# A change to a kernel

A Trainium2 kernel in raw Bass. Each change is traced through the code before it is run; then its result is given, and at the end why.

## The inputs

The reference program's inputs, by name, type and shape:

~~~text
x: float32 [8, 256, 128]
ctx_512: float32 [8, 64, 64]
g_xattn: float32 [1]
g_ffn: float32 [1]
L0_xattn_Wk: float32 [128, 128]
L0_xattn_bk: float32 [128]
L0_xattn_Wq: float32 [128, 128]
L0_xattn_bq: float32 [128]
L0_xattn_Wv: float32 [128, 128]
L0_xattn_bv: float32 [128]
L0_xattn_Wck: float32 [64, 128]
L0_xattn_bck: float32 [128]
L0_xattn_Wcq: float32 [128, 128]
L0_xattn_bcq: float32 [128]
L0_xattn_Wcv: float32 [64, 128]
L0_xattn_bcv: float32 [128]
L0_xattn_Wp: float32 [128, 128]
L0_xattn_bp: float32 [128]
L0_ffn_Wr: float32 [128, 8]
L0_ffn_br: float32 [8]
L0_ffn_ln_g: float32 [128]
L0_ffn_ln_b: float32 [128]
L0_ffn_W1: float32 [8, 128, 512]
L0_ffn_b1: float32 [8, 512]
L0_ffn_W2: float32 [8, 512, 128]
L0_ffn_b2: float32 [8, 128]
~~~

## The kernel

This version passes the check below. Parts that the changes do not touch are left out, as marked.

~~~python
from contextlib import ExitStack
import concourse.bass as bass
from concourse import mybir
ALU = mybir.AluOpType
ACT = mybir.ActivationFunctionType
AX_X = mybir.AxisListType.X
F32 = mybir.dt.float32
BF16 = mybir.dt.bfloat16
I32 = mybir.dt.int32
U32 = mybir.dt.uint32
P = 128
B = 8
T = 256
TC = 64
C = 128
H = 16
D = C // H
NP = H // 2
NT = B * T // P
E = 8
F = 512
FC = F // P
SCALE = float(D) ** -0.5
EPS = 1e-5
NEG = -1e30
R = 2 * D
NS = 2
SHIFT = 3 * R
QROWS, KROWS = 4 * R, 3 * R
QRUNS = [(0, 0, 4 * R), (4 * R, 0, 2 * R), (6 * R, 0, R)]
KRUNS = [(0, 0, 3 * R), (4 * R, R, 2 * R), (6 * R, 2 * R, R)]
XW = 2 * C + 2
DEAD = 1 << 20
RING = 3
VW = 48
NBLK = NT + E - 1
STRIDE = B * T + P
NSLOT = E * STRIDE + P
U = 6
NRT = 16
def build(nc, a, out):
    nchunk = 4
    CT = 4
    with ExitStack() as ctx:
        def sb(name, shape, dt=F32):
            return ctx.enter_context(nc.sbuf_tensor(name, shape, dt))
        def sem(name):
            return ctx.enter_context(nc.semaphore(name))
        def buf(b):
            return int(isinstance(b, int) and b == B - 2)
        def dram(name, shape, dt):
            return nc.dram_tensor(name, shape, dt, kind="Internal").ap()
        ps_all = ctx.enter_context(nc.psum_tensor("ps_all", [P, 8 * 512], F32))
        def pb(i, n=1):
            return ps_all[:, 512 * i:512 * (i + n)]
        q_scr = dram("q_scr", [B, 2, QROWS, NP * T], BF16)
        k_scr = dram("k_scr", [B, KROWS, NP * T], BF16)
        kc_scr = dram("kc_scr", [KROWS, NP * B * TC], BF16)
        m_scr = dram("m_scr", [2 * B, NS, 32, P], BF16)
        xs_scr = dram("xs_scr", [NSLOT, XW], F32)
        x_sb = sb("x_sb", [P, NT, C])
        rcd = sb("rcd", [P, 2, 2, XW])
        v_all = sb("v_all", [P, NT, C])
        vc_all = sb("vc_all", [P, B, C])
        K = sb("K", [P, RING, NP, 2, T], BF16)
        K0 = sb("K0", [P, NP * T], BF16)
        QQ = sb("QQ", [P, RING, 2, NP, T], BF16)
        Kc = sb("Kc", [P, NP * B, 2, TC], BF16)
        probs = sb("probs", [P, NP, 1024])
        Vz = sb("Vz", [P, 2, 2, H // 2, VW])
        Vcz = sb("Vcz", [P, 2, NP // 2, 32])
        ident = sb("ident", [P, P])
        ident_bf = sb("ident_bf", [P, P], BF16)
        causal = sb("causal", [P, P], BF16)
        before = sb("before", [P, P], BF16)
        ones_bf = sb("ones_bf", [P, P], BF16)
        half_neg = sb("half_neg", [P, 2 * NT])
        eps2 = sb("eps2", [P, 2])
        wpack = sb("wpack", [P, 5 * C + E])
        w_q = wpack[:, 0:3 * C].rearrange("p (j c) -> p j c", j=3)
        w_v = wpack[:, 3 * C:4 * C]
        w_p = wpack[:, 4 * C:5 * C]
        w_r = wpack[:, 5 * C:5 * C + E]
        cpack = sb("cpack", [TC, 2 * C])
        w_ck, w_cv = cpack[:, 0:C], cpack[:, C:2 * C]
        cols = sb("cols", [P, 12])
        b_col = cols[:, 0:4]
        bv_col = cols[:, 4:6]
        ln_g, ln_b = cols[:, 6:7], cols[:, 7:8]
        own_rows = cols[:, 8:10]
        one_rows = cols[:, 10:12]
        rpack = sb("rpack", [P, C + E + 2])
        bp_bc = rpack[:, 0:C]
        br_bc = rpack[:, C:C + E]
        gate_x = rpack[:, C + E:C + E + 2]
        bvs = sb("bvs", [P, 1])
        bvs_w = sb("bvs_w", [P, P])
        att_bias = sb("att_bias", [P, C])
        tanh_g = sb("tanh_g", [P, 2])
        ctx_sb = sb("ctx_sb", [P, 4, TC])
        ctxT = sb("ctxT", [TC, B * TC])
        ctxT2 = sb("ctxT2", [TC, B, 2, TC])
        st6 = sb("st6", [P, NT, 6])
        mv = sb("mv", [P, NT, 2])
        rstd = sb("rstd", [P, NT])
        xh = sb("xh", [P, 2, CT, C])
        xT = sb("xT", [P, 2, CT * P])
        flat = probs[:].rearrange("p n q -> p (n q)")
        full = flat[:, 0:1536].rearrange("p (j t) -> p j t", j=3)
        rest = flat[:, 1536:3072].rearrange("p (j t) -> p j t", j=3)
        piece = [flat[:, 3072 + 2304 * i:5376 + 2304 * i].bitcast(BF16).rearrange("p (j i t) -> p j i t", j=3, i=3)
                 for i in range(2)]
        kflat = K[:].rearrange("p r n h t -> p (r n h t)").bitcast(F32)
        cfull = kflat[:, 2048:2560]
        cpiece = kflat[:, 2560:3328].bitcast(BF16).rearrange("p (i t) -> p i t", i=3)
        zrows = kflat[:, 0:NP * T // 2].bitcast(BF16)
        Kc0 = kflat[:, 4096:6144].bitcast(BF16)
        top = sb("top", [P, NP // 2, 16])
        M = sb("M", [P, P])
        shift = sb("shift", [32, NS, P], BF16)
        o_sb = sb("o_sb", [P, 512])
        rec = sb("rec", [P, 32])
        yn = sb("yn", [P, 2, 2, 64])
        y_sb = sb("y_sb", [P, 2, C])
        yT = sb("yT", [P, T])
        xb = sb("xb", [P, 2, C])
        w1 = sb("w1", [P, E, F])
        w2 = sb("w2", [P, E, FC, C])
        b1_bc = kflat[:, 0:E * F].rearrange("p (e f) -> p e f", e=E)
        b2_bc = kflat[:, E * F:E * F + E * C].rearrange("p (e c) -> p e c", e=E)
        zrow = sb("zrow", [P, XW])
        iota_i = sb("iota_i", [P, 32], I32)
        iota = sb("iota", [P, 32])
        st6z = sb("st6z", [P, 2, 6])
        mvz = sb("mvz", [P, 2, 2])
        rs = sb("rs", [P, 4, 2])
        z = sb("z", [P, 2, C])
        zT = sb("zT", [P, T])
        logit = sb("logit", [P, 2, E])
        top1 = sb("top1", [P, 2])
        last = sb("last", [P, 2])
        work = sb("work", [P, 2, E])
        ties = sb("ties", [P, 2, E])
        onehot = sb("onehot", [P, 2, E], BF16)
        gate = sb("gate", [P, 2])
        desc = sb("desc", [P, E])
        tok_i = sb("tok_i", [P, 2], I32)
        tok = sb("tok", [P, 2])
        region_i = sb("region_i", [P, E], I32)
        region = sb("region", [P, E])
        fill = sb("fill", [P, E])
        fill_i = sb("fill_i", [P, E], I32)
        pos = sb("pos", [P, 2, E])
        slot_f = sb("slot_f", [P, 2])
        slot = sb("slot", [P, 2, 2], I32)
        count = sb("count", [P, E])
        iota_p = sb("iota_p", [P, 32])
        over = sb("over", [P, E, NT])
        nblk = sb("nblk", [P, E])
        nb = [sb("nb_a", [P, E]), sb("nb_b", [P, E])]
        jump = sb("jump", [P, E])
        passed = sb("passed", [P, NBLK, E])
        own_f = sb("own_f", [P, NBLK])
        owner = sb("owner", [P, NBLK], I32)
        row_f = sb("row_f", [P, NBLK])
        row_i = sb("row_i", [P, NBLK], I32)
        at = [0]
        def part(width, n):
            found = [flat[:, at[0] + width * i:at[0] + width * i + width] for i in range(n)]
            at[0] += width * n
            return found
        xnT = part(P, 2)
        hid = part(F, 2)
        hidT = part(F, 2)
        yb = part(C, 2)
        yg = part(C + 1, U)
        rx = part(XW, U)
        s_stand_sp = sem("sp_wait_stands_alone")
        s_stand_pool = sem("pool_wait_stands_alone")
        s_stand_dve = sem("dve_wait_stands_alone")
        s_w = sem("weights_loaded")
        s_x = [sem(f"x_loaded_{c}") for c in range(4)]
        s_cst = sem("constants_made")
        s_zero = sem("operands_zeroed")
        s_init = sem("scratch_rows_written")
        s_tanh = sem("tanh_done")
        s_wp = sem("wp_scaled")
        s_bvs = sem("value_bias_summed")
        s_bmm = sem("bias_product_done")
        s_abias = sem("attention_bias_done")
        s_ctxT = sem("context_transposed")
        s_ctxs = sem("context_copied")
        s_kcps = sem("context_keys_projected")
        s_kcf = sem("context_keys_full")
        s_kcp = sem("context_pieces_step")
        s_kcw = sem("context_pieces_written")
        s_kcl = sem("context_keys_loaded")
        s_vcps = sem("context_values_projected")
        s_vc = sem("context_values_copied")
        s_st = sem("stats_step")
        s_rstd = sem("rstd_done")
        s_xh = sem("xhat_done")
        s_xTp = sem("xhat_transposed")
        s_xT = sem("xT_copied")
        s_pr = sem("projections_done")
        s_full = sem("projections_copied")
        s_v = sem("values_copied")
        s_pw = [sem(f"pieces_written_{c}") for c in range(4)]
        s_p1 = sem("first_piece_done")
        s_p2 = sem("rest_done")
        s_p2b = sem("second_piece_done")
        s_p3 = sem("third_piece_done")
        s_kcpad = sem("context_keys_padded")
        s_ldq = sem("queries_loaded")
        s_ldk = sem("keys_loaded")
        s_pad = sem("keys_padded")
        s_s = sem("scores_ready")
        s_red = sem("scores_reduced")
        s_m = sem("maxima_step")
        s_mt = sem("maxima_transposed")
        s_n1 = sem("shift1_done")
        s_n2 = sem("shift2_done")
        s_mw = sem("shift_written")
        s_mr = sem("shift_rows_loaded")
        s_stt = sem("scoresT_ready")
        s_exp = sem("exp_done")
        s_sel = sem("probs_masked")
        s_vz = sem("v_blocks_ready")
        s_vcz = sem("vc_blocks_ready")
        s_pv = sem("pv_done")
        s_osb = sem("o_copied")
        s_ot = sem("o_transposed")
        s_rec = sem("reciprocal_done")
        s_yn = sem("heads_normalised")
        s_y = sem("y_summed")
        s_yt = sem("y_transposed")
        s_yts = sem("yT_copied")
        s_xb = sem("x_plus_bias")
        s_att = sem("attention_projected")
        s_x1 = sem("x1_done")
        s_ew = sem("expert_weights_loaded")
        s_eb = sem("expert_biases_loaded")
        s_xsz = sem("slots_zeroed")
        s_io = sem("iota_made")
        s_zst = sem("ffn_stats_step")
        s_zr = sem("ffn_rstd_step")
        s_z = sem("z_done")
        s_zTp = sem("z_transposed")
        s_zT = sem("zT_copied")
        s_lgp = sem("logits_projected")
        s_lg = sem("logits_done")
        s_xn = sem("expert_input_done")
        s_rt = sem("routing_step")
        s_ge = sem("gate_exp_done")
        s_rkp = sem("ranks_counted")
        s_slot = sem("slots_done")
        s_sc = [sem("tokens_scattered"), sem("tokens_scattered_b")]
        s_xc = sem("x1_copied_to_records")
        s_pre = sem("routing_constants_made")
        s_dead = sem("dead_slots_written")
        s_rx = [sem(f"block_loaded_{i}") for i in range(U)]
        s_gT = sem("block_transposed")
        s_gTc = sem("block_copied")
        s_h = sem("hidden_projected")
        s_hc = sem("hidden_biased")
        s_hT = sem("hidden_transposed")
        s_hTc = sem("hidden_activated")
        s_yp = sem("expert_output_projected")
        s_yc = sem("expert_output_biased")
        s_yw = [sem(f"output_written_{i}") for i in range(U)]
        s_yb = sem("expert_output_biased_b")
        def score_banks(hf, j):
            if isinstance(hf, int) and hf < 3:
                g = 4 * hf + j
                if g < 4:
                    return ((6, 7), (0, 5))[g % 2], g - 2 if g >= 2 else None
                return ((2, 3), (4, 5), (0, 1))[g % 3], 3 if g < 7 else g - 3
            return (0, 1), 4 * hf + j - 1
        block = ctx.enter_context(nc.Block())
        weights = [(wpack[:], a["wpack"]), (cpack[:], a["cpack"]), (cols[:], a["cols"]),
                   (rpack[:], a["rpack"].partition_broadcast(P)),
                   (ctx_sb[:], a["ctx"].rearrange("(t p) c -> p t c", p=P))]
        NLD = 3
        def dead_slots(eng, experts):
            eng.wait_ge(s_slot, 1)
            for e in experts:
                row = eng.value_load(fill_i[0:1, e:e + 1], min_val=0, max_val=E * STRIDE)
                eng.dma_start(xs_scr[bass.ds(row, P)], zrow[:]).then_inc(s_dead, 16)
        @block.sync
        def _(sp):
            for c in range(nchunk):
                sp.dma_start(x_sb[:, CT * c:CT * c + CT, :],
                             a["x"][CT * P * c:CT * P * (c + 1)].rearrange("(t p) c -> p t c", p=P)).then_inc(s_x[c], 16)
                if c == 0:
                    for dst, src in weights:
                        sp.dma_start(dst, src).then_inc(s_w, 16)
            for dst, src in ((w1[:], a["w1"].rearrange("e p f -> p e f")),
                             (w2[:], a["w2"].rearrange("e (k p) c -> p e k c", p=P))):
                sp.dma_start(dst, src).then_inc(s_ew, 16)
            sp.wait_ge(s_zero, 1)
            for ty in range(2):
                sp.dma_start(q_scr[:, ty, SHIFT:QROWS, :].rearrange("b r t -> r b t"),
                             zrows[0:R].unsqueeze(1).to_broadcast([R, B, NP * T])).then_inc(s_init, 16)
            def write_context_keys():
                sp.wait_ge(s_kcp, 4)
                sp.dma_start(kc_scr.rearrange("(i r) (n t) -> (r n) i t", i=3, n=NP), cpiece).then_inc(s_kcw, 16)
            def load_context_keys():
                sp.wait_ge(s_kcw, 16)
                for run in KRUNS:
                    sp.dma_start(Kc0[run[0]:run[0] + run[2]], kc_scr[run[1]:run[1] + run[2]]).then_inc(s_kcl, 16)
            def write_pieces(c):
                for j in range(3):
                    sp.wait_ge(s_p3, 3 * c + j + 1)
                    for bb in range(2):
                        b = 2 * c + bb
                        dst = k_scr[b] if j == 1 else q_scr[b, j // 2, 0:SHIFT]
                        sp.dma_start(dst.rearrange("(i r) (n t) -> (r n) i t", i=3, n=NP),
                                     piece[c % 2][:, j, :, bb * T:(bb + 1) * T]).then_inc(s_pw[c], 16)
            def load(b):
                if not isinstance(b, int) or b >= 1:
                    sp.wait_ge(s_ldq, 16 * NLD * b)
                    sp.sem_inc(s_stand_sp, 1)
                    sp.wait_ge(s_ldk, 16 * NLD * b)
                    sp.sem_inc(s_stand_sp, 1)
                if not isinstance(b, int) or b >= 1:
                    sp.wait_ge(s_pad, 2 * b)
                    sp.sem_inc(s_stand_sp, 1)
                for run in KRUNS:
                    sp.dma_start(K0[run[0]:run[0] + run[2], :],
                                 k_scr[bass.ds(b, 1), run[1]:run[1] + run[2]].rearrange("o r t -> r (o t)")
                                 ).then_inc(s_ldk, 16)
                for run in QRUNS:
                    sp.dma_start(QQ[run[0]:run[0] + run[2], bass.ds(b % RING, 1)].rearrange("r o y n t -> r (o y) (n t)"),
                                 q_scr[bass.ds(b, 1), :, run[1]:run[1] + run[2], :]
                                 .rearrange("o y r t -> r (o y) t")).then_inc(s_ldq, 16)
            def shifts(hf, b, half):
                sp.wait_ge(s_n2, hf + 1)
                sp.sem_inc(s_stand_sp, 1)
                sp.dma_start(m_scr[bass.ds(hf, 1)].rearrange("o i r q -> r (o i) q"), shift[:]).then_inc(s_mw, 16)
                sp.wait_ge(s_mw, 16 * (hf + 1))
                sp.sem_inc(s_stand_sp, 1)
                sp.dma_start(QQ[SHIFT:SHIFT + 2 * NS, bass.ds(b % RING, 1), :, 4 * half:4 * half + 4, :]
                             .rearrange("i o y n t -> i (o y) (n t)"),
                             m_scr[bass.ds(hf, 1)].rearrange("o i (h y r) q -> (o i h) y (r q)", h=2, y=2)
                             ).then_inc(s_mr, 16)
                sp.wait_ge(s_mr, 16 * (hf + 1))
                sp.sem_inc(s_stand_sp, 1)
            write_pieces(0)
            write_context_keys()
            sp.wait_ge(s_init, 32)
            sp.wait_ge(s_zero, 4)
            sp.wait_ge(s_pw[0], 16 * 6)
            load(0)
            load_context_keys()
            write_pieces(1)
            write_pieces(2)
            sp.wait_ge(s_zero, 12)
            load(1)
            write_pieces(3)
            for c in range(1, nchunk):
                sp.wait_ge(s_pw[c], 16 * 6)
            load(2)
            sp.wait_ge(s_io, 4)
            sp.dma_start(xs_scr[E * STRIDE:NSLOT], zrow[:]).then_inc(s_xsz, 16)
            shifts(0, 0, 0)
            shifts(1, 0, 1)
            def body(b, ld, m0, m1):
                if ld:
                    sp.wait_ge(s_stt, 8 * b)
                    sp.sem_inc(s_stand_sp, 1)
                    load(b + 2)
                if m0:
                    shifts(2 * b + 2, b + 1, 0)
                if m1:
                    shifts(2 * b + 3, b + 1, 1)
            body(0, False, True, True)
            with sp.Fori(1, 6) as b:
                body(b, True, True, True)
            body(6, False, True, True)
            sp.wait_ge(s_stt, 8 * B)
            sp.dma_start(kflat[:, 0:E * (F + C)], a["bpack"].partition_broadcast(P)).then_inc(s_eb, 16)
            dead_slots(sp, range(E // 2))
            def load_block(j, v):
                if not isinstance(j, int) or j >= U:
                    sp.wait_ge(s_yc, 2 * (j - U) + 2)
                    sp.sem_inc(s_stand_sp, 1)
                row = sp.value_load(row_i[0:1, bass.ds(j, 1)], min_val=0, max_val=E * STRIDE)
                sp.dma_start(rx[v], xs_scr[bass.ds(row, P)]).then_inc(s_rx[v], 16)
            sp.wait_ge(s_slot, 2)
            sp.wait_ge(s_sc[0], 32 * (B - 1))
            sp.wait_ge(s_sc[1], 32)
            sp.wait_ge(s_dead, 16 * E)
            sp.wait_ge(s_xsz, 16)
            for n in range(U):
                load_block(n, n)
            with sp.Fori(1, NBLK // U) as i:
                for n in range(U):
                    load_block(U * i + n, n)
            for j in range(NBLK - NBLK % U, NBLK):
                load_block(j, j % U)
        @block.gpsimd
        def _(pool):
            pool.memset(ident[:], 0.0).then_inc(s_cst, 1)
            pool.memset(causal[:], 0.0).then_inc(s_cst, 1)
            pool.memset(before[:], 1.0).then_inc(s_cst, 1)
            pool.memset(half_neg[:], -0.5).then_inc(s_cst, 1)
            pool.memset(ones_bf[:], 1.0).then_inc(s_cst, 1)
            pool.memset(eps2[:], EPS).then_inc(s_cst, 1)
            pool.wait_ge(s_cst, 6)
            pool.affine_select(out=ident[:], in_=ident[:], compare_op=ALU.not_equal, fill=1.0, base=0,
                               pattern=[[-1, P]], channel_multiplier=1).then_inc(s_cst, 1)
            pool.affine_select(out=causal[:], in_=causal[:], compare_op=ALU.is_ge, fill=NEG, base=0,
                               pattern=[[-1, P]], channel_multiplier=1).then_inc(s_cst, 1)
            pool.affine_select(out=before[:], in_=before[:], compare_op=ALU.is_gt, fill=0.0, base=0,
                               pattern=[[1, P]], channel_multiplier=-1).then_inc(s_cst, 1)
            pool.wait_ge(s_cst, 9)
            pool.tensor_copy(ident_bf[:], ident[:]).then_inc(s_cst, 1)
            def qq0(i):
                return QQ[:, i].rearrange("p y n t -> p (y n t)").bitcast(F32)
            def rstd_of(c):
                sl = slice(CT * c, CT * c + CT)
                pool.wait_ge(s_st, 3 * (c + 1))
                pool.tensor_tensor(rstd[:, sl], rstd[:, sl], half_neg[:, 0:CT], ALU.pow).then_inc(s_rstd, 1)
            rstd_of(0)
            for c in range(nchunk):
                if c == 0:
                    pool.memset(kflat[:, 0:NP * T // 2], 0.0).then_inc(s_zero, 1)
                    rstd_of(1)
                    pool.memset(Kc0.bitcast(F32), 0.0).then_inc(s_zero, 1)
                    rstd_of(2)
                    rstd_of(3)
                    pool.memset(qq0(0), 0.0).then_inc(s_zero, 1)
                    pool.memset(K0[:].bitcast(F32), 0.0).then_inc(s_zero, 1)
                for j in range(3):
                    last = 0 if j == 1 else 2
                    pool.wait_ge(s_p2b, 3 * c + j + 1)
                    if j == 0 and c >= 2:
                        pool.wait_ge(s_pw[c - 2], 16 * 6)
                    pool.tensor_tensor(piece[c % 2][:, j, last, :], rest[:, j, :], piece[c % 2][:, j, 1, :],
                                       ALU.subtract).then_inc(s_p3, 1)
                if c == 0:
                    pool.memset(M[:], 0.0).then_inc(s_zero, 1)
                    pool.memset(Vz[:], 0.0).then_inc(s_zero, 1)
                    pool.memset(Vcz[:], 0.0).then_inc(s_zero, 1)
                    pool.wait_ge(s_zero, 7)
                    pool.memset(Vz[:, :, :, :, 24:25], 1.0).then_inc(s_zero, 1)
                    pool.memset(Vcz[0:64, :, :, 8:9], 1.0).then_inc(s_zero, 1)
                    pool.wait_ge(s_zero, 9)
                    pool.memset(Vcz[64:128, :, :, 24:25], 1.0).then_inc(s_zero, 1)
                    pool.wait_ge(s_zero, 10)
                    pool.memset(qq0(1), 0.0).then_inc(s_zero, 1)
                    pool.memset(qq0(2), 0.0).then_inc(s_zero, 1)
                if c == 1:
                    pool.iota(iota_i[:], pattern=[[1, 32]], base=0, channel_multiplier=0).then_inc(s_io, 1)
                    pool.iota(tok_i[:], pattern=[[P, 2]], base=0, channel_multiplier=1).then_inc(s_io, 1)
                    pool.memset(zrow[:], 0.0).then_inc(s_io, 1)
                    pool.wait_ge(s_io, 3)
                    pool.memset(zrow[:, XW - 1:XW].bitcast(I32), DEAD).then_inc(s_io, 1)
                    pool.iota(region_i[:], pattern=[[STRIDE, E]], base=0, channel_multiplier=0).then_inc(s_io, 1)
                    pool.tensor_copy(iota[:], iota_i[:]).then_inc(s_io, 1)
            def v_blocks(hf, b, half):
                if not isinstance(hf, int) or hf >= 2:
                    pool.wait_ge(s_pv, hf - 1)
                    pool.sem_inc(s_stand_pool, 1)
                pool.tensor_copy(Vz[:, half, :, :, 16:24],
                                 v_all[:, bass.ds(2 * b, 2), 64 * half:64 * half + 64]
                                 .rearrange("p k (h d) -> p k h d", d=D)).then_inc(s_vz, 1)
            def select(b, k):
                pool.wait_ge(s_exp, 8 * b + k + 1)
                pool.sem_inc(s_stand_pool, 1)
                v = probs[:, k, :].rearrange("p (g q) -> p g q", q=256)[:, :, 0:128]
                pool.affine_select(out=v, in_=v, compare_op=ALU.is_ge, fill=0.0, base=0,
                                   pattern=[[0, 4], [1, P]], channel_multiplier=-1).then_inc(s_sel, 1)
            def y_sum(hf, half):
                pool.wait_ge(s_yn, hf + 1)
                if half == 0 and (not isinstance(hf, int) or hf >= 2):
                    pool.wait_ge(s_yt, bass_half(hf))
                pool.tensor_tensor(y_sb[:, :, 64 * half:64 * half + 64], yn[:, 0], yn[:, 1], ALU.add).then_inc(s_y, 1)
            def bass_half(hf):
                return hf // 2
# ... lines 481 to 494 left out
            def record(b):
                pool.wait_ge(s_xn, 2 * b + 2)
                pool.sem_inc(s_stand_pool, 1)
                pool.tensor_copy(rcd[:, buf(b), :, C:2 * C], x_sb[:, bass.ds(2 * b, 2), :]).then_inc(s_xc, 1)
# ... lines 499 to 507 left out
            def body(b, prev3, prev2, prev, cur):
                for k in range(NP):
                    if prev3 and k == 2:
                        record(b - 3)
                    if prev3 and k == 4:
                        scatter(b - 3)
                    if cur:
                        if k == 0:
                            v_blocks(2 * b, b, 0)
                        if k == 4:
                            v_blocks(2 * b + 1, b, 1)
                        select(b, k)
                    if prev and k == 0:
                        y_sum(2 * b - 2, 0)
                    if prev2 and k == 1:
                        ffn_norm(b - 2)
                    if prev:
                        if k == 3:
                            y_sum(2 * b - 1, 1)
                        if k == 4:
                            if not isinstance(b, int) or b >= 2:
                                pool.wait_ge(s_x1, b - 1)
                            pool.sem_inc(s_stand_pool, 1)
                            pool.tensor_tensor(
                                xb[:], x_sb[:, bass.ds(2 * b - 2, 2), :],
                                att_bias[:].unsqueeze(1).to_broadcast([P, 2, C]), ALU.add).then_inc(s_xb, 1)
            pool.wait_ge(s_zero, 10)
            pool.wait_ge(s_v, nchunk)
            pool.wait_ge(s_vc, 2)
            body(0, False, False, False, True)
# ... lines 538 to 545 left out
            def write_out(j, v):
                pool.wait_ge(s_yc, 2 * j + 2)
                pool.sem_inc(s_stand_pool, 1)
                pool.indirect_dma_start(out=out, out_offset=bass.IndirectOffsetOnAxis(
                    ap=yg[v][:, C:C + 1].bitcast(U32), axis=0), in_=yg[v][:, 0:C], in_offset=None,
                    bounds_check=B * T - 1, oob_is_err=False).then_inc(s_yw[v], 16)
# ... lines 552 to 559 left out
        def _(act):
# ... lines 561 to 566 left out
            def xT_copy(c):
                act.wait_ge(s_xTp, c + 1)
                if c >= 2:
                    act.wait_ge(s_pr, 4 * (c - 1))
                act.copy(xT[:, c % 2], pb(5 * (c % 2))).then_inc(s_xT, 1)
            xT_copy(0)
            act.wait_ge(s_wp, 2)
            for c in range(nchunk):
                if c >= 2:
                    act.wait_ge(s_pw[c - 2], 16 * 6)
                for j in range(3):
                    first, scale = (2, 1.0) if j == 1 else (0, SCALE)
                    act.wait_ge(s_pr, 4 * c + j + 1)
                    act.activation(piece[c % 2][:, j, first, :], pb(1 + j), ACT.Identity, bias=b_col[:, j:j + 1],
                                   scale=scale).then_inc(s_p1, 1)
                    if c:
                        act.wait_ge(s_p2, 3 * (c - 1) + j + 1)
                    act.activation(full[:, j, :], pb(1 + j), ACT.Identity, bias=b_col[:, j:j + 1],
                                   scale=scale).then_inc(s_full, 1)
                    if j == 1 and c < nchunk - 1:
                        xT_copy(c + 1)
                if c == 0:
                    act.wait_ge(s_kcps, 1)
                    act.activation(cfull, pb(6), ACT.Identity, bias=b_col[:, 3:4]).then_inc(s_kcf, 1)
            def exp(b, k):
                act.wait_ge(s_stt, 8 * b + k + 1)
                if not isinstance(b, int) or b >= 1:
                    act.wait_ge(s_pv, 2 * b - 1 + k // 4)
                act.activation(probs[:, k, :], pb(2 + 2 * (k % 2), 2), ACT.Exp).then_inc(s_exp, 1)
# ... lines 596 to 604 left out
            def shift1(hf):
                act.wait_ge(s_mt, hf + 1)
                if not isinstance(hf, int) or hf >= 1:
                    act.wait_ge(s_mw, 16 * hf)
                act.activation(shift[:, 0, :], pb(7)[0:32, 0:P], ACT.Copy, scale=-1.0).then_inc(s_n1, 1)
            def o_copy(hf):
                act.wait_ge(s_pv, hf + 1)
                if not isinstance(hf, int) or hf >= 1:
                    act.wait_ge(s_ot, hf)
                act.copy(o_sb[:], pb(6)).then_inc(s_osb, 1)
            def yT_copy(b):
                act.wait_ge(s_yt, b + 1)
                act.copy(yT[:], pb(7)[:, 0:T]).then_inc(s_yts, 1)
            def zT_copy(b):
                act.wait_ge(s_zTp, b + 1)
                act.copy(zT[:], pb(7)[:, 0:T]).then_inc(s_zT, 1)
            def body(b, prev2, prev, cur, m):
                for k in range(NP):
                    if cur:
                        if k == 2:
                            vc_blocks(2 * b, b, 0)
                        if k == 6:
                            vc_blocks(2 * b + 1, b, 1)
                        exp(b, k)
                    if prev and k == 1:
                        o_copy(2 * b - 1)
                    if m and k == 1:
                        shift1(2 * b + 2)
                    if prev2 and k == 2:
                        zT_copy(b - 2)
                    if prev2 and k == 6:
                        gate_exp(b - 2)
                    if cur and k == 5:
                        o_copy(2 * b)
                    if m and k == 5:
                        shift1(2 * b + 3)
                    if prev and k == 6:
                        yT_copy(b - 1)
                    if prev2 and k == 7:
                        xn_norm(b - 2)
# ... lines 645 to 653 left out
            def gate_exp(b):
                act.wait_ge(s_rt, NRT * b + 2)
                act.activation(work[:], work[:], ACT.Exp).then_inc(s_ge, 1)
# ... lines 657 to 669 left out
            def block_T(j, v):
                act.wait_ge(s_gT, j + 1)
                if not isinstance(j, int) or j >= 2:
                    act.wait_ge(s_h, j - 1)
                act.activation(xnT[v], pb(6 + v)[:, 0:P], ACT.Identity, bias=ln_b, scale=ln_g).then_inc(s_gTc, 1)
            def hidden_T(j, v):
                act.wait_ge(s_hT, j + 1)
                if not isinstance(j, int) or j >= 2:
                    act.wait_ge(s_yp, j - 1)
                act.activation(hidT[v], pb(2 + v), ACT.Relu).then_inc(s_hTc, 1)
            def step(j, n, first, last):
                if not last:
                    block_T(j + 1, (n + 1) % 2)
                if not first:
                    hidden_T(j - 1, (n + 1) % 2)
# ... lines 685 to 694 left out
        def _(dve):
            def pad_keys(b):
                dve.wait_ge(s_ldk, 16 * NLD * (b + 1))
                if not isinstance(b, int) or b >= RING:
                    dve.wait_ge(s_stt, 8 * (b - RING) + 8)
                for h in range(2):
                    dve.tensor_scalar(K[:, bass.ds(b % RING, 1), :, h, :].rearrange("p o n t -> p (o n) t"),
                                       K0[:].rearrange("p (n t) -> p n t", n=NP), own_rows[:, h:h + 1],
                                       one_rows[:, h:h + 1], ALU.mult, ALU.add).then_inc(s_pad, 1)
# ... lines 704 to 724 left out
            def split(c):
                for j in range(3):
                    at = 3 * c + j
                    first = 2 if j == 1 else 0
                    dve.wait_ge(s_full, at + 1)
                    if c:
                        dve.wait_ge(s_p3, at - 2)
                    dve.tensor_tensor(rest[:, j, :], full[:, j, :], piece[c % 2][:, j, first, :],
                                      ALU.subtract).then_inc(s_p2, 1)
                    dve.wait_ge(s_p2, at + 1)
                    if j == 0 and c >= 2:
                        dve.wait_ge(s_pw[c - 2], 16 * 6)
                    dve.tensor_copy(piece[c % 2][:, j, 1, :], rest[:, j, :]).then_inc(s_p2b, 1)
            stats(0)
            dve.wait_ge(s_w, 16 * len(weights))
# ... lines 740 to 751 left out
            stats(3)
            for c in range(nchunk):
                if c < nchunk - 2:
                    xhat(c + 2)
                if c < nchunk - 1:
                    split(c)
                dve.wait_ge(s_pr, 4 * c + 4)
# ... lines 759 to 776 left out
                if c == 2:
                    pad_keys(0)
                    dve.wait_ge(s_kcl, 16 * 3)
                    for h in range(2):
# ... lines 781 to 783 left out
            def reduce(hf, j):
                g = 4 * hf + j
                at = score_banks(hf, j)[0]
                for i in range(2):
                    dve.wait_ge(s_s, 2 * g + i + 1)
                    dve.tensor_reduce(top[:, j, 8 * i:8 * i + 8], pb(at[i]).rearrange("p (g k) -> p g k", k=64), AX_X,
                                      ALU.max).then_inc(s_red, 1)
            def maxima(hf):
                Mv = M[:, 0:32].rearrange("p (h y n u) -> p y h n u", y=2, h=2, n=4)
                dve.wait_ge(s_red, 8 * hf + 8)
                if not isinstance(hf, int) or hf >= 1:
                    dve.wait_ge(s_mt, hf)
                dve.tensor_reduce(Mv[:, 0, :, :, 1].rearrange("p h n -> p n h"),
                                  top[:, :, 0:8].rearrange("p n (h g) -> p n h g", h=2), AX_X, ALU.max).then_inc(s_m, 1)
                dve.tensor_reduce(Mv[:, 0, :, :, 0].rearrange("p h n -> p n h"),
                                  top[:, :, 8:12].rearrange("p n (h g) -> p n h g", h=2), AX_X, ALU.max).then_inc(s_m, 1)
                for u in range(2):
                    dve.tensor_copy(Mv[:, 1, :, :, u].rearrange("p h n -> p n h"),
                                    top[:, :, 12 + 2 * u:14 + 2 * u]).then_inc(s_m, 1)
                dve.wait_ge(s_m, 4 * hf + 4)
            def shift2(hf):
                dve.wait_ge(s_n1, hf + 1)
                dve.scalar_tensor_tensor(out=shift[:, 1, :], in0=pb(7)[0:32, 0:P], scalar=-1.0,
                                         in1=shift[:, 0, :], op0=ALU.mult, op1=ALU.subtract).then_inc(s_n2, 1)
            def normalise(hf):
                O = pb(7).rearrange("p (g r) -> p g r", r=16)
# ... lines 810 to 816 left out
            def x1(b):
                dve.wait_ge(s_att, b + 1)
                dve.wait_ge(s_xb, b + 1)
                dve.tensor_tensor(x_sb[:, bass.ds(2 * b, 2), :], pb(7)[:, 0:2 * C]
                                  .rearrange("p (u c) -> p u c", u=2), xb[:], ALU.add).then_inc(s_x1, 1)
# ... lines 822 to 841 left out
            def logits(b):
                dve.wait_ge(s_lgp, b + 1)
                dve.tensor_tensor(logit[:],
                                  pb(7)[:, 0:2 * E].rearrange("p (t e) -> p t e", t=2),
                                  br_bc.unsqueeze(1).to_broadcast([P, 2, E]), ALU.add).then_inc(s_lg, 1)
            two = lambda v: v.unsqueeze(1).to_broadcast([P, 2, E])
            each = lambda v: v.unsqueeze(2).to_broadcast([P, 2, E])
            def choose(b, n):
                at = NRT * b
                if n == 1:
                    dve.wait_ge(s_lg, b + 1)
                    dve.tensor_reduce(top1[:], logit[:], AX_X, ALU.max).then_inc(s_rt, 1)
                if n == 2:
                    dve.wait_ge(s_rt, at + 1)
                    dve.tensor_tensor(work[:], logit[:], each(top1[:]), ALU.subtract).then_inc(s_rt, 1)
                if n == 3:
                    dve.wait_ge(s_rt, at + 1)
                    dve.tensor_tensor(ties[:], logit[:], each(top1[:]), ALU.is_equal).then_inc(s_rt, 1)
                if n == 4:
                    dve.wait_ge(s_rt, at + 3)
                    dve.tensor_tensor(ties[:], ties[:], two(desc[:]), ALU.mult).then_inc(s_rt, 1)
                if n == 5:
                    dve.wait_ge(s_rt, at + 4)
                    dve.tensor_reduce(last[:], ties[:], AX_X, ALU.max).then_inc(s_rt, 1)
                if n == 6:
                    dve.wait_ge(s_rt, at + 5)
                    dve.tensor_tensor(onehot[:], two(desc[:]), each(last[:]), ALU.is_equal).then_inc(s_rt, 1)
            def place(b, n):
                at = NRT * b
                if n == 7:
                    dve.wait_ge(s_ge, b + 1)
                    dve.tensor_reduce(gate[:], work[:], AX_X, ALU.add).then_inc(s_rt, 1)
                if n == 8:
                    dve.wait_ge(s_rt, at + 7)
                    dve.reciprocal(gate[:], gate[:]).then_inc(s_rt, 1)
                if n == 9:
                    dve.wait_ge(s_rt, at + 8)
                    if isinstance(b, int) and b != B - 2:
                        dve.wait_ge(s_xn, 2 * b + 2)
                    dve.tensor_scalar(rcd[:, buf(b), :, 2 * C], gate[:], tanh_g[:, 1:2], None, ALU.mult).then_inc(s_rt, 1)
                if n == 10:
                    dve.wait_ge(s_rkp, b + 1)
                    dve.tensor_tensor(pos[:], pb(7)[:, P:P + 2 * E].rearrange("p (t e) -> p t e", t=2), two(fill[:]),
                                      ALU.add).then_inc(s_rt, 1)
                if n == 11:
                    dve.wait_ge(s_rt, at + 10)
                    dve.tensor_tensor(fill[:], fill[:], pb(7)[:, P + 2 * E:P + 3 * E], ALU.add).then_inc(s_rt, 1)
                if n == 12:
                    dve.wait_ge(s_rt, at + 10)
                    dve.tensor_tensor(pos[:], pos[:], onehot[:], ALU.mult).then_inc(s_rt, 1)
                if n == 13:
                    dve.wait_ge(s_rt, at + 12)
                    dve.tensor_reduce(slot_f[:], pos[:], AX_X, ALU.add).then_inc(s_rt, 1)
                if n == 14:
                    dve.tensor_copy(rcd[:, buf(b), :, 2 * C + 1].bitcast(I32), tok[:]).then_inc(s_rt, 1)
                if n == 15:
                    dve.wait_ge(s_rt, at + 14)
                    dve.tensor_scalar(tok[:], tok[:], float(T), None, ALU.add).then_inc(s_rt, 1)
                if n == 16:
                    dve.wait_ge(s_rt, at + 13)
                    dve.tensor_copy(slot[:, buf(b)], slot_f[:]).then_inc(s_rt, 1)
            def body(b, prev3, prev2, prev, p1a, p1b):
                for k in range(NP):
                    if prev3:
                        for n in ((7,), (8,), (12,), (13, 14), (15, 16))[k] if k < 5 else ():
                            place(b - 3, n)
                    if (p1a and k < 4) or (p1b and k >= 4):
                        reduce(2 * b + 3 + k // 4, k % 4)
                    if prev and k == 0:
                        normalise(2 * b - 2)
                    if prev2 and k == 0:
                        ffn_stats(b - 2)
                    if prev2 and k == 1:
                        z_norm(b - 2)
                    if p1a and k == 1:
                        shift2(2 * b + 2)
                    if p1b and k == 2:
                        pad_keys(b + 2)
                    if prev and k == 3:
                        normalise(2 * b - 1)
                    if prev2 and k == 4:
                        logits(b - 2)
                    if p1a and k == 5:
                        shift2(2 * b + 3)
                    if prev and k == 7:
                        x1(b - 1)
                    if (p1a and k == 3) or (p1b and k == 7):
                        maxima(2 * b + 3 + k // 4)
                    if prev3 and k == 1:
                        for n in (9, 10, 11):
                            place(b - 3, n)
                    if prev2:
                        for n in ((1,), (2, 3), (4,), (5, 6))[k - 4] if k >= 4 else ():
                            choose(b - 2, n)
            for hf in range(3):
                for j in range(4):
                    reduce(hf, j)
                    if hf and j == 2:
                        shift2(hf - 1)
                maxima(hf)
                if hf == 0:
                    split(nchunk - 1)
                    pad_keys(1)
            dve.wait_ge(s_io, 6)
            dve.tensor_scalar(desc[:], iota[:, 0:E], -1.0, float(E), ALU.mult, ALU.add).then_inc(s_pre, 1)
            dve.tensor_copy(tok[:], tok_i[:]).then_inc(s_pre, 1)
            dve.tensor_copy(region[:], region_i[:]).then_inc(s_pre, 1)
            dve.tensor_copy(fill[:], region_i[:]).then_inc(s_pre, 1)
            dve.tensor_scalar(iota_p[:], iota[:], float(P), None, ALU.mult).then_inc(s_pre, 1)
            dve.wait_ge(s_pre, 5)
            body(0, False, False, False, True, True)
            body(1, False, False, True, True, True)
            body(2, False, True, True, True, True)
            with dve.Fori(3, 6) as b:
                body(b, True, True, True, True, True)
            body(6, True, True, True, True, False)
            body(7, True, True, True, False, False)
            body(8, True, True, True, False, False)
            body(9, True, True, False, False, False)
            body(10, True, False, False, False, False)
            step = [NRT * B]
            def did(ins):
                step[0] += 1
                ins.then_inc(s_rt, 1)
                dve.wait_ge(s_rt, step[0])
            dve.tensor_copy(fill_i[:], fill[:]).then_inc(s_slot, 1)
            did(dve.tensor_tensor(count[:], fill[:], region[:], ALU.subtract))
            did(dve.tensor_tensor(over[:], count[:].unsqueeze(2).to_broadcast([P, E, NT]),
                                  iota_p[:, 0:NT].unsqueeze(1).to_broadcast([P, E, NT]), ALU.is_gt))
            did(dve.tensor_reduce(nblk[:], over[:], AX_X, ALU.add))
            a_, b_ = nblk, nb[0]
            for sh in (1, 2, 4):
                dve.tensor_copy(b_[:, 0:sh], a_[:, 0:sh]).then_inc(s_rt, 1)
                step[0] += 1
                did(dve.tensor_tensor(b_[:, sh:E], a_[:, sh:E], a_[:, 0:E - sh], ALU.add))
                a_, b_ = b_, nb[1] if b_ is nb[0] else nb[0]
            did(dve.tensor_tensor(passed[:], iota[:, 0:NBLK].unsqueeze(2).to_broadcast([P, NBLK, E]),
                                  a_[:].unsqueeze(1).to_broadcast([P, NBLK, E]), ALU.is_ge))
            did(dve.tensor_reduce(own_f[:], passed[:], AX_X, ALU.add))
            did(dve.tensor_scalar(own_f[:], own_f[:], float(E - 1), None, ALU.min))
            did(dve.tensor_copy(owner[:], own_f[:]))
            did(dve.tensor_scalar(jump[:], nblk[:], -float(P), float(STRIDE), ALU.mult, ALU.add))
            did(dve.tensor_tensor(passed[:], passed[:], jump[:].unsqueeze(1).to_broadcast([P, NBLK, E]), ALU.mult))
            did(dve.tensor_reduce(row_f[:], passed[:], AX_X, ALU.add))
            did(dve.tensor_tensor(row_f[:], row_f[:], iota_p[:, 0:NBLK], ALU.add))
            did(dve.tensor_scalar(row_f[:], row_f[:], float(E * STRIDE), None, ALU.min))
            dve.tensor_copy(row_i[:], row_f[:]).then_inc(s_slot, 1)
            def bias1(j, n):
                e = dve.value_load(owner[0:1, bass.ds(j, 1)], min_val=0, max_val=E - 1)
                dve.wait_ge(s_h, j + 1)
                if not isinstance(j, int) or j >= 2:
                    dve.wait_ge(s_hT, j - 1)
                dve.tensor_tensor(hid[n % 2], pb(n % 2), b1_bc[:, bass.ds(e, 1), :].rearrange("p o f -> p (o f)"),
                                  ALU.add).then_inc(s_hc, 1)
            def bias2(j, v, turn):
                e = dve.value_load(owner[0:1, bass.ds(j, 1)], min_val=0, max_val=E - 1)
                dve.wait_ge(s_yp, j + 1)
                dve.tensor_tensor(yb[v % 2], pb(4 + v % 2)[:, 0:C], b2_bc[:, bass.ds(e, 1), :]
                                  .rearrange("p o f -> p (o f)"), ALU.add).then_inc(s_yb, 1)
                if not isinstance(turn, int) or turn >= 1:
                    dve.wait_ge(s_yw[v], 16 * turn)
                dve.tensor_copy(yg[v][:, C:C + 1].bitcast(I32), rx[v][:, XW - 1:XW].bitcast(I32)).then_inc(s_yc, 1)
                dve.wait_ge(s_yb, j + 1)
                dve.scalar_tensor_tensor(out=yg[v][:, 0:C], in0=yb[v % 2], scalar=rx[v][:, 2 * C:2 * C + 1],
                                         in1=rx[v][:, C:2 * C], op0=ALU.mult, op1=ALU.add).then_inc(s_yc, 1)
            dve.wait_ge(s_eb, 16)
            for n in range(U):
                bias1(n, n)
                if n >= 2:
                    bias2(n - 2, n - 2, 0)
            for j in (U, U + 1):
                bias1(j, j % U)
                bias2(j - 2, j - 2, 0)
            last_turn = (NBLK - 2) // U
            with dve.Fori(1, last_turn) as i:
                for n in range(U):
                    bias1(U * i + n + 2, n)
                    bias2(U * i + n, n, i)
            for j in range(U * last_turn, NBLK):
                if j + 2 < NBLK:
                    bias1(j + 2, j % U)
                bias2(j, j % U, last_turn)
        @block.tensor
        def _(pe):
            pe.wait_ge(s_cst, 10)
            pe.wait_ge(s_w, 16 * len(weights))
            for i in range(4):
                ins = pe.transpose(pb(7)[0:TC, P * i:P * i + P], ctx_sb[:, i, :], ident[:])
            ins.then_inc(s_ctxT, 1)
            def transposes(c):
                pe.wait_ge(s_xh, c + 1)
                if c >= 2:
                    pe.wait_ge(s_xT, c - 1)
                for i in range(CT):
                    ins = pe.transpose(pb(5 * (c % 2))[:, P * i:P * i + P], xh[:, c % 2, i, :], ident[:])
                ins.then_inc(s_xTp, 1)
            def context_values(i, bank):
                for j in range(4):
                    ins = pe.matmul(pb(bank)[:, C * j:C * j + C],
                                    ctxT2[:, 4 * i + j].rearrange("p u t -> p (u t)"), w_cv, start=True, stop=True)
                ins.then_inc(s_vcps, 1)
            transposes(0)
            for c in range(nchunk):
                pe.wait_ge(s_xT, c + 1)
                for j in range(3):
                    if c:
                        pe.wait_ge(s_full, 3 * (c - 1) + j + 1)
                    pe.matmul(pb(1 + j), w_q[:, j, :], xT[:, c % 2], start=True, stop=True).then_inc(s_pr, 1)
                    if j == 1 and c < nchunk - 1:
                        transposes(c + 1)
                if c:
# ... lines 1053 to 1106 left out
            def pv(hf, half):
# ... lines 1108 to 1112 left out
                O = pb(6)
# ... lines 1114 to 1132 left out
            def max_T(hf):
                pe.wait_ge(s_m, 4 * hf + 4)
                pe.transpose(pb(7)[:, 0:P], M[:], ident[:]).then_inc(s_mt, 1)
            def o_T(hf):
                pe.wait_ge(s_osb, hf + 1)
                for i in range(4):
                    ins = pe.transpose(pb(7)[:, P * i:P * i + P], o_sb[:, P * i:P * i + P], ident[:])
                ins.then_inc(s_ot, 1)
            def y_T(b):
                pe.wait_ge(s_y, 2 * b + 2)
                for i in range(2):
                    ins = pe.transpose(pb(7)[:, P * i:P * i + P], y_sb[:, i, :], ident[:])
                ins.then_inc(s_yt, 1)
            def project(b):
                pe.wait_ge(s_yts, b + 1)
                for i in range(2):
                    ins = pe.matmul(pb(7)[:, C * i:C * i + C], yT[:, P * i:P * i + P], w_p, start=True, stop=True)
                ins.then_inc(s_att, 1)
            def z_T(b):
                pe.wait_ge(s_z, 2 * b + 2)
                for i in range(2):
                    ins = pe.transpose(pb(7)[:, P * i:P * i + P], z[:, i, :], ident[:])
                ins.then_inc(s_zTp, 1)
            def route(b):
                pe.wait_ge(s_zT, b + 1)
                for i in range(2):
                    ins = pe.matmul(pb(7)[:, E * i:E * i + E], zT[:, P * i:P * i + P], w_r, start=True, stop=True)
                ins.then_inc(s_lgp, 1)
# ... lines 1161 to 1234 left out
            for hf in range(3):
# ... lines 1236 to 1238 left out
                if hf == 1:
                    pe.wait_ge(s_full, 3 * nchunk)
                    pe.wait_ge(s_v, nchunk)
                for j in range(4):
                    pass1(hf, hf // 2, hf % 2, j)
# ... lines 1244 to 1258 left out
            def block_T(j, v, turn):
                pe.wait_ge(s_rx[v], 16 * (turn + 1))
                if not isinstance(j, int) or j >= 2:
                    pe.wait_ge(s_gTc, j - 1)
                pe.transpose(pb(6 + v % 2)[:, 0:P], rx[v][:, 0:C], ident[:]).then_inc(s_gT, 1)
            def expert(j):
                return pe.value_load(owner[0:1, bass.ds(j, 1)], min_val=0, max_val=E - 1)
            def hidden(j, n, e):
                pe.wait_ge(s_gTc, j + 1)
                if not isinstance(j, int) or j >= 2:
                    pe.wait_ge(s_hc, j - 1)
                pe.matmul(pb(n % 2), xnT[n % 2], w1[:, bass.ds(e, 1), :].rearrange("p o f -> p (o f)"),
                          start=True, stop=True).then_inc(s_h, 1)
            def hidden_T(j, v):
                pe.wait_ge(s_hc, j + 1)
                if not isinstance(j, int) or j >= 2:
                    pe.wait_ge(s_hTc, j - 1)
                for k in range(FC):
                    ins = pe.transpose(pb(2 + v)[:, P * k:P * k + P], hid[v][:, P * k:P * k + P], ident[:])
                ins.then_inc(s_hT, 1)
            def outp(j, v, e):
                pe.wait_ge(s_hTc, j + 1)
                if not isinstance(j, int) or j >= 2:
                    pe.wait_ge(s_yb, j - 1)
                for k in range(FC):
                    ins = pe.matmul(pb(4 + v)[:, 0:C], hidT[v][:, P * k:P * k + P],
                                    w2[:, bass.ds(e, 1), k, :].rearrange("p o c -> p (o c)"),
                                    start=(k == 0), stop=(k == FC - 1))
                ins.then_inc(s_yp, 1)
            def step(j, n, turn, e):
# ... lines 1289 to 1298 left out
                if not isinstance(j, int) or j >= 2:
                    outp(j - 2, n % 2, e[n - 2] if n >= 2 else expert(j - 2))
            pe.wait_ge(s_ew, 32)
            pe.wait_ge(s_slot, 2)
            block_T(0, 0, 0)
# ... lines 1304 to 1314 left out
def _by_row(w):
    return w.reshape(-1, NP, 2, D).transpose(0, 3, 2, 1).reshape(-1, C)
def kernel(**inputs):
# ... lines 1318 to 1327 left out
    arrays = {
# ... lines 1329 to 1336 left out
        "bpack": np.concatenate([ffn("b1").reshape(-1), ffn("b2").reshape(-1)]),
        "w1": ffn("W1"), "w2": ffn("W2"),
    }
    arrays = {k: np.ascontiguousarray(v) for k, v in arrays.items()}
    nc = bacc.Bacc("TRN2", target_bir_lowering=False, num_devices=1)
    aps = {k: nc.dram_tensor("in_" + k, v.shape, mybir.dt.from_np(v.dtype), kind="ExternalInput").ap()
           for k, v in arrays.items()}
    out = nc.dram_tensor("out", [B * T, C], F32, kind="ExternalOutput").ap()
# ... lines 1345 to 1348 left out
~~~

## The check

Each version is built for the chip and then run in the instruction-level simulator with its race detector on. The run must end, and the outputs must be finite and agree with the reference within bounds. A version can fail by a data race, a semaphore race, a deadlock, NaN or inf, wrong values, a read of memory that it has not written, or a refusal by the build. The simulator fills memory that was never written with NaN and refuses most reads of bytes that still belong to an earlier tile.

## Change 1, to the kernel above

~~~diff
--- before.py
+++ after.py
@@ -106,9 +106,10 @@
         xh = sb("xh", [P, 2, CT, C])
         xT = sb("xT", [P, 2, CT * P])
         flat = probs[:].rearrange("p n q -> p (n q)")
-        full = flat[:, 0:1536].rearrange("p (j t) -> p j t", j=3)
-        rest = flat[:, 1536:3072].rearrange("p (j t) -> p j t", j=3)
-        piece = [flat[:, 3072 + 2304 * i:5376 + 2304 * i].bitcast(BF16).rearrange("p (j i t) -> p j i t", j=3, i=3)
+        w12 = sb("w12", [P, E * F + E * FC * C])
+        full = w12[:, 0:1536].rearrange("p (j t) -> p j t", j=3)
+        rest = w12[:, 1536:3072].rearrange("p (j t) -> p j t", j=3)
+        piece = [w12[:, 3072 + 2304 * i:5376 + 2304 * i].bitcast(BF16).rearrange("p (j i t) -> p j i t", j=3, i=3)
                  for i in range(2)]
         kflat = K[:].rearrange("p r n h t -> p (r n h t)").bitcast(F32)
         cfull = kflat[:, 2048:2560]
@@ -124,8 +125,8 @@
         y_sb = sb("y_sb", [P, 2, C])
         yT = sb("yT", [P, T])
         xb = sb("xb", [P, 2, C])
-        w1 = sb("w1", [P, E, F])
-        w2 = sb("w2", [P, E, FC, C])
+        w1 = w12[:, 0:E * F].rearrange("p (e f) -> p e f", e=E)
+        w2 = w12[:, E * F:].rearrange("p (e k c) -> p e k c", e=E, k=FC)
         b1_bc = kflat[:, 0:E * F].rearrange("p (e f) -> p e f", e=E)
         b2_bc = kflat[:, E * F:E * F + E * C].rearrange("p (e c) -> p e c", e=E)
         zrow = sb("zrow", [P, XW])
@@ -294,9 +295,6 @@
                 if c == 0:
                     for dst, src in weights:
                         sp.dma_start(dst, src).then_inc(s_w, 16)
-            for dst, src in ((w1[:], a["w1"].rearrange("e p f -> p e f")),
-                             (w2[:], a["w2"].rearrange("e (k p) c -> p e k c", p=P))):
-                sp.dma_start(dst, src).then_inc(s_ew, 16)
             sp.wait_ge(s_zero, 1)
             for ty in range(2):
                 sp.dma_start(q_scr[:, ty, SHIFT:QROWS, :].rearrange("b r t -> r b t"),
@@ -356,14 +354,18 @@
             write_pieces(2)
             sp.wait_ge(s_zero, 12)
             load(1)
-            write_pieces(3)
-            for c in range(1, nchunk):
+            for c in range(1, nchunk - 1):
                 sp.wait_ge(s_pw[c], 16 * 6)
             load(2)
+            shifts(0, 0, 0)
+            write_pieces(3)
+            shifts(1, 0, 1)
+            sp.wait_ge(s_pw[3], 16 * 6)
+            for dst, src in ((w1, a["w1"].rearrange("e p f -> p e f")),
+                             (w2, a["w2"].rearrange("e (k p) c -> p e k c", p=P))):
+                sp.dma_start(dst, src).then_inc(s_ew, 16)
             sp.wait_ge(s_io, 4)
             sp.dma_start(xs_scr[E * STRIDE:NSLOT], zrow[:]).then_inc(s_xsz, 16)
-            shifts(0, 0, 0)
-            shifts(1, 0, 1)
             def body(b, ld, m0, m1):
                 if ld:
                     sp.wait_ge(s_stt, 8 * b)
@@ -940,8 +942,9 @@
                         shift2(hf - 1)
                 maxima(hf)
                 if hf == 0:
+                    pad_keys(1)
+                if hf == 2:
                     split(nchunk - 1)
-                    pad_keys(1)
             dve.wait_ge(s_io, 6)
             dve.tensor_scalar(desc[:], iota[:, 0:E], -1.0, float(E), ALU.mult, ALU.add).then_inc(s_pre, 1)
             dve.tensor_copy(tok[:], tok_i[:]).then_inc(s_pre, 1)
~~~

### Trace

1. The hunks in order.
   - a) A new tensor `w12` [128, 8192] F32 appears. `full`, `rest` and `piece` move from `flat` (bytes of `probs`) to `w12`.
   - b) `w1` and `w2` become views of `w12`: columns 0:4096 and 4096:8192.
   - c) The early DMAs into `w1` and `w2` (`s_ew`) are removed from the start of SP's program.
   - d) SP: `load(2)` and `shifts(0, 0, 0)` precede `write_pieces(3)`. Then come `shifts(1, 0, 1)`, a wait on `s_pw[3]`, the weight DMAs, and the `xs_scr` zeroing.
   - e) DVE: `pad_keys(1)` stays after `hf == 0`, and `split(nchunk - 1)` moves after `maxima(2)`.

2. Space and views. E*F = 4096 and E*FC*C = 8*4*128 = 4096, so `w12` has exactly the width of the two tensors it replaces, and growth is zero. `piece[0]` covers 3072:5376 and `piece[1]` covers 5376:7680, inside 8192. Each is 2304 F32 = 4608 BF16 = 3*3*512, as before. `w1` and `w2` are now access patterns; `w1[:, bass.ds(e, 1), :]` indexes them as `b1_bc` is already indexed, and the DMAs take `w1` without `[:]`. Operand shapes and partition starts are unchanged.

3. Could the weight DMA overwrite pieces still in use? Its neighbours are `sp.wait_ge(s_pw[3], 16 * 6)` before it and, earlier, the loop over chunks 1 and 2 and the wait on `s_pw[0]`. Each chunk has 3*2 DMAs of 16, so 96 means all landed. That covers every DMA read of `piece[0]` and `piece[1]`.
   - `full`: DVE's subtract reads it and increments `s_p2`; DVE waits `s_p2 >= at + 1` before the copy that increments `s_p2b`.
   - `rest`: Pool's subtract waits `s_p2b` and increments `s_p3`.
   - SP waits `s_p3` at 10, 11, 12 in `write_pieces(3)`. The last ACT write of `full` (`s_full` 12) is waited on by DVE within the same chain.
   
   Every visible access to columns 0:7680 therefore precedes the weights.

4. Do the weights arrive before their readers? PE has `pe.wait_ge(s_ew, 32)` before `block_T(0, 0, 0)`. Two DMAs of 16 sum to exactly 32, the only wait value shown, so the shared semaphore is sound. `hidden` and `outp` are the only printed readers.

5. Is there a cycle through the moved `split(3)`? DVE must first finish `reduce` for hf 0..2, `pad_keys(1)`, `shift2(0)`, `shift2(1)` and the maxima.
   - `pad_keys(1)` waits `s_ldk >= 96`. SP issues `load(1)` after `write_pieces(2)`, which needs `s_p3` 9, from `split(2)` in DVE's chunk loop at c = 2. `s_zero` 12 comes from Pool's c = 0 block. Nothing here needs chunk 3.
   - `load(2)` waits `s_pad >= 4`, `s_ldk >= 96` and `s_ldq >= 96`: `pad_keys(0)` and `pad_keys(1)` give 4.
   - `shift2(0)` needs `s_n1` 1, from ACT after `s_mt` 1. It gives `s_n2` 1, which admits SP's `shifts(0, 0, 0)`.
   - `shift2(1)` needs `s_n1` 2. ACT's `shift1(1)` waits `s_mw >= 16`, written by `shifts(0, 0, 0)`, which now stands before `write_pieces(3)`. With the old SP order this would have closed a cycle; the move opens it.
   - `maxima(2)` waits `s_red` 24 and `s_mt` 2.
   
   Then `split(3)` runs, Pool finishes c = 3, SP passes `write_pieces(3)`, and `shifts(1, 0, 1)` finds `s_n2` 2 already there.

6. Does PE need chunk 3's split inside its first loop? At `hf == 1` it waits `s_full >= 12` and `s_v >= 4`. ACT's chunk 3 `full` writes wait `s_p2` 7, 8, 9 from `split(2)`, and its piece writes wait `s_pw[1]`, so 12 is reached without `split(3)`. `pass1` and lines 1236 to 1238 are not printed; no printed wait there concerns `s_p3` or `s_pw[3]`.

7. Does anything before `split(3)` need Pool, which now waits longer at c = 3 on `s_p2b` 10? Pool's constant work stands before its chunk loop, and its `s_zero` and `s_io` work belongs to c = 0 and c = 1. The scores, maxima and shifts of hf 0..2 pass through PE, DVE, ACT and SP only. Pool's `body(0)` starts late, which delays `select` and later work. DVE's `body(0)` comes after `split(3)` on DVE, so that delay cannot return to it.

8. `split(3)` itself. Its waits are `s_full` 10..12, `s_p3` at 7, 8, 9 (chunk 2's subtract has left `rest`), `s_p2` 10..12, and `s_pw[1]` before the first copy into `piece[1]`. ACT's `first` piece write for chunk 3 waited `s_pw[1]` too. ACT will not write `full` again. Moving it later removes no guard, and no counter has another incrementer.

9. What relied on the old early wait for `s_pw[3]`? Before, `exp` overwrote `probs`, which held the pieces, and the order came through SP, `shifts` and `s_mr`. Now `exp(0, 0)` may run before chunk 3 is written out, but `probs` and `w12` are different tensors. The other uses of `flat`, such as `rx` and `hid`, come in the expert phase.

   The DRAM side: `load(2)` reads batch 2, from chunk 1, and `s_pw[1]` is waited on. `load(3)` needs chunk 1, loads 4 and 5 chunk 2, loads 6 and 7 chunk 3. The last two follow `s_pw[3]`, since SP's `body` comes later.

10. `pad_keys(1)` ahead of `split(3)`: it writes K slot 1, F32 columns 2048:4096 of `kflat`, where `cfull` and `cpiece` lived. `load_context_keys` waited `s_kcw` 16 and precedes `load(1)`, which `pad_keys(1)` waits for. `s_kcw` follows `s_kcp` 4. The context bytes are therefore finished with.

11. Shift rows: `shifts(0, 0, 0)` writes heads 0..3 of `QQ` slot 0 after `s_n2` 1, which follows all reduces of hf 0, so `pass1(0)` has read them. `load(2)` writes slot 2. The buffer `shift` is rewritten by ACT only after `s_mw` 16, and DVE's half follows ACT through `s_n1`. `s_mw` and `s_mr` are waited to full value inside each `shifts`. The later `xs_scr` dump row is still waited on through `s_xsz` before block loads.

12. Weighing. The riskiest new access is the weight DMA over `full`, `rest` and `piece`, closed by `sp.wait_ge(s_pw[3], 16 * 6)` together with the `s_p3` chain. The riskiest order is SP against DVE, closed by `shifts(0, 0, 0)` standing before `write_pieces(3)`. A left-out wait by ACT or PE on `s_pw[3]` before the second shift could still block, but no printed line needs one. The forecast is a pass.

Verdict before the run: it passes the check (chance of passing: 87 in 100).

### Result

The version passed the check.

## Why change 1 passed

A near version failed with a data race:

~~~text
RaceCondition: Single-core race (core 0)
READ(probs) without proper synchronization with prior op WRITE(probs) which is Activation instruction #36, but this READ is only synchronized with Activation instructions through #35.
Prior Instruction I-1303 : ACT Activation wait:S[scoresT_ready]>=1 out=[dt.float32@probs_set:[[8192, 128], [1, 1024]]] in=[dt.float32@ps_all_set+1024:[[4096, 128], [1, 1024]], 0, 1, 0] func=ActivationFunctionType.Exp  update:S[exp_done]++1
[cut]
~~~

From that version to this one:

~~~diff
--- before.py
+++ after.py
@@ -107,7 +107,8 @@
         xT = sb("xT", [P, 2, CT * P])
         flat = probs[:].rearrange("p n q -> p (n q)")
-        full = flat[:, 0:1536].rearrange("p (j t) -> p j t", j=3)
-        rest = flat[:, 1536:3072].rearrange("p (j t) -> p j t", j=3)
-        piece = [flat[:, 3072 + 2304 * i:5376 + 2304 * i].bitcast(BF16).rearrange("p (j i t) -> p j i t", j=3, i=3)
+        w12 = sb("w12", [P, E * F + E * FC * C])
+        full = w12[:, 0:1536].rearrange("p (j t) -> p j t", j=3)
+        rest = w12[:, 1536:3072].rearrange("p (j t) -> p j t", j=3)
+        piece = [w12[:, 3072 + 2304 * i:5376 + 2304 * i].bitcast(BF16).rearrange("p (j i t) -> p j i t", j=3, i=3)
                  for i in range(2)]
         kflat = K[:].rearrange("p r n h t -> p (r n h t)").bitcast(F32)
@@ -125,6 +126,6 @@
         yT = sb("yT", [P, T])
         xb = sb("xb", [P, 2, C])
-        w1 = sb("w1", [P, E, F])
-        w2 = sb("w2", [P, E, FC, C])
+        w1 = w12[:, 0:E * F].rearrange("p (e f) -> p e f", e=E)
+        w2 = w12[:, E * F:].rearrange("p (e k c) -> p e k c", e=E, k=FC)
         b1_bc = kflat[:, 0:E * F].rearrange("p (e f) -> p e f", e=E)
         b2_bc = kflat[:, E * F:E * F + E * C].rearrange("p (e c) -> p e c", e=E)
@@ -295,7 +296,4 @@
                     for dst, src in weights:
                         sp.dma_start(dst, src).then_inc(s_w, 16)
-            for dst, src in ((w1[:], a["w1"].rearrange("e p f -> p e f")),
-                             (w2[:], a["w2"].rearrange("e (k p) c -> p e k c", p=P))):
-                sp.dma_start(dst, src).then_inc(s_ew, 16)
             sp.wait_ge(s_zero, 1)
             for ty in range(2):
@@ -364,4 +362,7 @@
             shifts(1, 0, 1)
             sp.wait_ge(s_pw[3], 16 * 6)
+            for dst, src in ((w1, a["w1"].rearrange("e p f -> p e f")),
+                             (w2, a["w2"].rearrange("e (k p) c -> p e k c", p=P))):
+                sp.dma_start(dst, src).then_inc(s_ew, 16)
             sp.wait_ge(s_io, 4)
             sp.dma_start(xs_scr[E * STRIDE:NSLOT], zrow[:]).then_inc(s_xsz, 16)
~~~

The easiest break was the overlay on `probs`. In the passing kernel `full` was `flat[:, 0:1536]`, bytes of `probs`. `exp(0, 0)` waits `s_stt`; PE's lines that raise it are left out, but they should need the shift rows loaded by `shifts(0, 0, 0)`. SP issued that after `write_pieces(3)`, whose `sp.wait_ge(s_p3, 3 * c + j + 1)` reaches 12, so `split(3)` was finished before any exponential.

The change puts `shifts(0, 0, 0)` ahead of `write_pieces(3)` and `split(nchunk - 1)` after `maxima(2)`. `exp(0, 0)` may then run before DVE reads `full`. The line that keeps this safe is `full = w12[:, 0:1536]...`, with `rest` and `piece` moved too: the exponentials write another tensor.

The near version still took `full` from `flat`. Its message names the write as an `Exp` on `S[scoresT_ready]>=1` into `probs`, 1024 columns from the start, which is `exp(0, 0)`. The read is not named. Likely it is `split(3)`'s subtract of `full[:, 0]` or `full[:, 1]`, since `rest` starts at column 1536 and `piece` at 3072.

The weight DMA over the new home is held by `sp.wait_ge(s_pw[3], 16 * 6)`. The rule, from the code and the message: an overlay that one engine reads may be rewritten by another engine only after a wait that covers its last read.

On a chip. No chip run of this version is shown, and a pass in the simulator leaves that open.

The trace in hindsight. The forecast was right. Step 9 decided it: it saw `exp(0, 0)` may run before chunk 3 is written out and that `probs` and `w12` differ. Step 5 correctly found the cycle that the SP move avoids. Step 11 is false in "heads 0..3": `4 * half:4 * half + 4` indexes `NP = H // 2 = 8`, so these are pairs 0..3, eight heads. Its "dump row" is 128 rows, `E * STRIDE:NSLOT`. Neither touches the verdict. Steps 6, 7 and 11 rested on the left-out `pass1`; the pass settles the open doubt in step 12 about a hidden wait on `s_pw[3]`, in the simulator only.

To carry over. When a change reorders a queue so that a later phase can start earlier, check each buffer overlaid on that phase's output: if no wait still orders the last read before the overwrite, add one, or move the overlay to other bytes.
